# A change to a kernel

A Trainium2 kernel in raw Bass. Each change is traced through the code before it is run; then its result is given, and at the end why.

## The inputs

From the reference program:

~~~python
kernel_name = 'mk_prb_d1_jaxref_r4_3f738c'
~~~

The reference program's inputs, by name, type and shape:

~~~text
L0_attn_hidden_states: float32 [2, 1024, 1024]
L0_attn_q_weight: float32 [1024, 1024]
L0_attn_q_scale: float32 [1024]
L0_attn_k_weight: float32 [256, 1024]
L0_attn_k_scale: float32 [256]
L0_attn_v_weight: float32 [256, 1024]
L0_attn_v_scale: float32 [256]
L0_attn_o_weight: float32 [1024, 1024]
L0_attn_o_scale: float32 [1024]
L0_ffn_gate_w: int32 [1024, 3584]
L0_ffn_gate_z: int32 [8, 3584]
L0_ffn_gate_s: float32 [8, 3584]
L0_ffn_up_w: int32 [1024, 3584]
L0_ffn_up_z: int32 [8, 3584]
L0_ffn_up_s: float32 [8, 3584]
L0_ffn_down_w: int32 [3584, 1024]
L0_ffn_down_z: int32 [28, 1024]
L0_ffn_down_s: float32 [28, 1024]
~~~

## The kernel

This version passes the check below. Parts that the changes do not touch are left out, as marked.

~~~python
import concourse.bass as bass
from concourse import mybir
from contextlib import ExitStack
P = 128
T, H = 2048, 1024
S = 1024
KT = H // P
I = 3584
IT = I // P
PAIRS = IT // 2
D = 32
FQ, FK = 8, 2
NC = T // 512
NX = T // P
EPS = 1e-5
FMAX = 3.4028234663852886e38
XS = 256.0
# ... lines 18 to 25 stand in the diff
RMAX = bass.bass_isa.ReduceOp.max
def round_of(u, kt):
    return 8 * u + kt
def duo_of(u, j, hp):
    return 8 * u + 2 * j + hp
GU_VISITS = 8 * IT
DN_VISITS = 2 * 2 * IT
HALF_VISITS = GU_VISITS + DN_VISITS
TURNS = (1, 2)
def gu_visit(hf, t, g):
    return HALF_VISITS * hf + 16 * (t // 2) + 2 * g + t % 2
def dn_visit(hf, oh, it, s):
    return HALF_VISITS * hf + GU_VISITS + 2 * IT * oh + 2 * it + s
DN_BLOCKS = 2 * (IT // 4)
HALF_BLOCKS = IT + DN_BLOCKS
def gu_block(hf, t):
    return HALF_BLOCKS * hf + t
def dn_block(hf, oh, q):
    return HALF_BLOCKS * hf + IT + (IT // 4) * oh + q
def block_visit(k):
    hf, j = k // HALF_BLOCKS, k % HALF_BLOCKS
    if j < IT:
        return gu_visit(hf, j, KT - 1)
    oh, q = (j - IT) // (IT // 4), (j - IT) % (IT // 4)
    return dn_visit(hf, oh, 4 * q + 3, 1)
class Tally:
    def __init__(self, sem):
        self.sem, self.base, self.n = sem, 0, 0
    def inc(self, ins):
# ... lines 55 to 62 left out
def layer_kernel(nc, x, wq, sq, wk, sk, wv, sv, wo, so, gw, gz, gs, uw, uz, us, dw, dz, ds, out, zscr, wscr, yscr, kscr, vscr, rscr):
# ... lines 64 to 67 left out
    add, sub, mult, amin, amax, iseq = ALU.add, ALU.subtract, ALU.mult, ALU.min, ALU.max, ALU.is_equal
    ctx = ExitStack()
    with ctx:
# ... lines 71 to 74 left out
        xT = sb("xT", [P, 2, 2, KT, S], f16)
# ... lines 76 to 82 left out
        znat = view(zone_b, 12, 3072, i32)[0:IT, :]
        zf16 = view(zone_b, 24, 1536, f16)[0:IT, :]
        bn = view(zone_b, 30, NX * 12).rearrange("p (n c) -> p n c", n=NX)
        wT = view(zone_b, 32, 6144, f16).rearrange("p (k c) -> p k c", k=KT)
# ... lines 87 to 104 left out
        wst = view(zone_b, 72, 512, i32)
# ... lines 106 to 110 left out
        woT = view(zone_b, 32, 4096, f16).rearrange("p (k c) -> p k c", k=KT)
# ... lines 112 to 116 left out
        snat_g = view(zone_b, 0, 1024)[0:IT, :].rearrange("t (g c) -> t g c", g=KT)
        snat_u = view(zone_b, 4, 1024)[0:IT, :].rearrange("t (g c) -> t g c", g=KT)
# ... lines 119 to 131 left out
        id16 = sb("id16", [P, P], f16)
        zone_c = sb("zone_c", [P, 736])
        zst = zone_c[:, 0:512].bitcast(f16).rearrange("p (n c) -> p n c", n=2)
        mrow = zone_c[:, 512:640].bitcast(f16).rearrange("p (n c) -> p n c", n=2)
        tab = zone_c[:, 0:IT * 16].rearrange("p (t m g) -> p t m g", t=IT, m=2)
        dtab = zone_c[:, IT * 16:IT * 24].rearrange("p (t o) -> p t o", t=IT)
        cmx = zone_c[:, IT * 24:IT * 26].rearrange("p (t m) -> p t m", t=IT)
        sm = sb("sm", [P, 274])
        def cols(a, n):
            return sm[:, a:a + n]
        ssum, spar, cc = cols(0, 20), cols(20, 20), cols(40, 20)
        mv = cols(60, 32).rearrange("p (n c) -> p n c", n=NX)
        ve, sd_, rs, t4 = cols(92, 4), cols(96, 4), cols(100, 4), cols(104, 4)
        fl, mark = cols(108, NX), cols(124, NX)
        cm, cmr, fac, gam = cols(140, 3), cols(143, 3), cols(146, 3), cols(149, 1)
        pmx, pmx2, pmr = (cols(190 + 28 * j, 28) for j in range(3))
        pmr2 = cols(60, 28)
        inv = view(zone_b, 12, 448).rearrange("p (t m g) -> p t m g", t=IT, m=2)
        dinv = view(zone_b, 14, 224).rearrange("p (t o) -> p t o", t=IT)
        few = view(zone_b, 15, 448, i32)
        flo = view(zone_b, 17, 64)
        own = view(zone_b, 18, 64)
        ps = ctx.enter_context(nc.psum_tensor("ps", [P, 8, 512], f32))
        def bank16(b):
            return ps[:, b, :].bitcast(f16)
        names = """x_in0 x_in1 x_in2 x_in3 w_in0 w_in1 par_in snat_in znat_in z_out ident sgn_done abs_done wT_pe wT_out
            stat_ok std_ok norm_ok xc_ok xp_ok h_ok l_ok xh_pe xl_pe xh_out xl_out snat_pe z_ok pmx_ok pmr_ok
            cm_ok cmr_ok fac_ok chain
            qkv_pe y_ok r_ok h2_ok lq_ok vr_ok v_pe v_out
# ... lines 161 to 167 stand in the diff
        s = {n: sem(n) for n in names}
        WSRC = [(wq, i * P) for i in range(FQ)] + [(wk, i * P) for i in range(FK)] + [(wv, i * P) for i in range(FK)]
        NW = len(WSRC)
        QKV = [10, 11] + list(range(10))
        block = ctx.enter_context(nc.Block())
        @block.sync
        def _(sp):
            w_sem = [s["w_in0"], s["w_in1"]]
            def load_x(bt):
                for i in range(4 * bt, 4 * bt + 4):
                    b, r0 = i // 8, (i % 8) * P
                    sp.dma_start(xs[:, i, :], x[b, r0:r0 + P, :]).then_inc(s[f"x_in{bt}"], 16)
            def load_w(k):
                if k >= 2:
                    sp.wait_ge(s["sgn_done"], k - 1)
                    sp.wait_ge(s["abs_done"], k - 1)
                src, w0 = WSRC[k]
                sp.dma_start(wraw[:, k % 2, :], src[w0:w0 + P, :]).then_inc(w_sem[k % 2], 16)
            load_x(0)
            load_w(0)
            load_w(1)
            load_x(1)
            for k, (v, n, c0) in enumerate(((sq, FQ, 0), (sk, FK, 8), (sv, FK, 10), (so, FQ, 12))):
                sp.dma_start(spar[:, c0:c0 + n], v.rearrange("(t p) -> p t", p=P),
                             allow_slow_non_contiguous=True).then_inc(s["par_in"], 16)
            for k in range(2, 6):
                load_w(k)
            load_x(2)
            for m, zsrc in enumerate((gz, uz)):
                sp.dma_start(znat[:, m * 1024:(m + 1) * 1024].rearrange("t (g c) -> t g c", g=KT),
                             zsrc.rearrange("g (t c) -> t g c", c=P)).then_inc(s["znat_in"], 16)
            sp.dma_start(znat[:, 2048:3072], dz).then_inc(s["znat_in"], 16)
# ... lines 200 to 204 left out
            sp.wait_ge(s["z_ok"], 1)
            sp.dma_start(zscr.rearrange("t m c -> t (m c)"), zf16).then_inc(s["z_out"], 16)
# ... lines 207 to 227 left out
                             vz[:, 8 * b:8 * b + 8, :, :].rearrange("p g k d -> p g (k d)")).then_inc(s["kv_out"], 16)
            def compact_sums(u):
                sp.wait_ge(s["evd_ok"], u + 1)
                for h in range(4):
                    sp.dma_start(dcp[32 * h:32 * h + 32, u % 2, :],
                                 den[32 * h:32 * h + 1, u % 2, :].rearrange("a (j i) -> a j i", i=16)
                                 ).then_inc(s[f"dc_in{u % 2}"], 16)
            def store_inverse(u):
                sp.wait_ge(s["rc_ok"], u + 1)
                sp.dma_start(rscr[u, :].rearrange("(p i) -> p i", i=16), dcp[:, u % 2, :]).then_inc(s["rs_out"], 16)
            def spread_inverse(u):
                sp.wait_ge(s["rs_out"], 16 * (u + 1))
                for h in range(4):
                    sp.dma_start(den[32 * h:32 * h + 32, u % 2, :], rscr[u, 512 * h:512 * h + 512].partition_broadcast(32)
                                 ).then_inc(s[f"rb_in{u % 2}"], 16)
            sp.wait_ge(s["lq_ok"], 20 + 1)
            sp.wait_ge(s["h2_ok"], 20)
            sp.wait_ge(s["v_out"], 4)
            store_kv(0)
            sp.wait_ge(s["qkv_pe"], 12 * NC)
            sp.wait_ge(s["kv_out"], 32)
            load_k(0)
            load_q(0)
            load_q(1)
            load_v(0)
            load_q(2)
            load_k(1)
            sp.wait_ge(s["lq_ok"], 40 + 1)
            sp.wait_ge(s["h2_ok"], 40)
# ... lines 257 to 299 stand in the diff
                    load_q(u + 3)
                    if u % 2 == 1:
                        if u == 11:
                            sp.wait_ge(s["kv_out"], 64)
                        load_k(u // 2 + 2)
# ... lines 305 to 311 stand in the diff
            wo_sem = [s["wo_in0"], s["wo_in1"]]
            for i in range(FQ):
                if i == 2:
                    store_inverse(UNITS - 1)
                    spread_inverse(UNITS - 1)
                if i >= 2:
                    sp.wait_ge(s["wosgn_ok"], i - 1)
                    sp.wait_ge(s["woabs_ok"], i - 1)
                sp.dma_start(woraw[:, i % 2, :], wo[i * P:(i + 1) * P, :]).then_inc(wo_sem[i % 2], 16)
            def load_block(k):
                hf, j, buf = k // HALF_BLOCKS, k % HALF_BLOCKS, k % RING
                if j < IT:
                    src = wscr[j, 0:2, :, :].rearrange("m p c -> p m c")
                    dst = ring[:, buf, :].rearrange("p (m c) -> p m c", m=2)
                else:
                    oh, q = (j - IT) // (IT // 4), (j - IT) % (IT // 4)
                    src = wscr[4 * q:4 * q + 4, 2, :, 512 * oh:512 * oh + 512].rearrange("t p c -> p t c")
                    dst = ring[:, buf, :].rearrange("p (t c) -> p t c", t=4)
                if k >= RING:
                    sp.wait_ge(s["second_pe"], block_visit(k - RING) + 1)
                sp.dma_start(dst, src).then_inc(s[f"wr_in{buf}"], 16)
            def store_y(ot, m0, b):
                for s2 in range(2):
                    sp.wait_ge(s["acc_ok"], m0 + s2 + 3)
                    sp.nop(nofuse=True)
                    sp.dma_start(yscr[bass.ds(ot, 1), :, b * S + s2 * 512:b * S + s2 * 512 + 512].rearrange("a p c -> p (a c)"),
                                 ro[:, 2 * b + s2, :]).then_inc(s[f"y_out{2 * b + s2}"], 16)
            def load_sums(hf, oh):
                src = yscr[4 * oh:4 * oh + 4, :, hf * S:(hf + 1) * S].rearrange("o p c -> p o c")
                sp.dma_start(sums(hf, oh), src).then_inc(s[f"y_in{2 * hf + oh}"], 16)
            def rows_of(of, hf, n):
                oh, th = n // 2, n % 2
                return of[hf, 512 * th:512 * th + 512, 512 * oh:512 * oh + 512].rearrange("(b p) c -> p b c", p=P)
            def load_rows(hf, n):
                sp.dma_start(rows(hf, n), rows_of(x, hf, n)).then_inc(s[f"xr_in{n % 2}"], 16)
# ... lines 347 to 354 stand in the diff
            load_block(1)
            for b in range(2):
                if b == 1:
                    sp.wait_ge(s["ol_ok"], UNITS)
                    load_block(2)
                    load_block(3)
                with sp.Fori(0, FQ) as ot:
                    store_y(ot, ot * 2 + 16 * b, b)
            for j in range(4):
                sp.wait_ge(s[f"y_out{j}"], 16 * FQ + 16)
            for k in range(RING, gu_block(0, IT - 1) + 1):
                load_block(k)
            for k in range(dn_block(0, 0, 0), dn_block(0, 0, 0) + RING):
                load_block(k)
            for oh in range(2):
                load_sums(0, oh)
            for k in range(dn_block(0, 0, 0) + RING, gu_block(1, 0) + RING):
                load_block(k)
            def turn_rows(j, n):
                sp.wait_ge(s["second_pe"], dn_visit(0, 1, IT - 1, 1) + 1)
                load_rows(0, n)
                load_rows(0, n + 1)
                load_block(gu_block(1, 2 * j + 2))
                load_block(gu_block(1, 2 * j + 3))
                store_rows(0, n)
                store_rows(0, n + 1)
                sp.wait_ge(s["out_ok"], 16 * (n + 2))
            turn_rows(TURNS[0], 0)
# ... lines 383 to 395 left out
        def _(pool):
            nc.gpsimd.memset(id32[:], 0.0).then_inc(s["ident"], 1)
            nc.gpsimd.memset(id16[:], 0.0).then_inc(s["ident"], 1)
            pool.wait_ge(s["ident"], 2)
            for m in (id32, id16):
                nc.gpsimd.affine_select(out=m[:], in_=m[:], compare_op=ALU.not_equal, fill=1.0, base=0,
                                        pattern=[[-1, P]], channel_multiplier=1).then_inc(s["ident"], 1)
            for bt in range(4):
                for j in range(2):
                    i = 4 * bt + 2 + j
                    pool.wait_ge(s["norm_ok"], 4 * bt + j + 1)
                    nc.gpsimd.tensor_scalar(xs[:, i, :], xs[:, i, :], 64.0, -64.0, amin, amax).then_inc(s["xp_ok"], 1)
            pool.wait_ge(s["cm_ok"], 1)
            nc.gpsimd.partition_all_reduce(cmr, cm, P, RMAX).then_inc(s["cmr_ok"], 1)
            pool.wait_ge(s["qkv_pe"], 12 * NC)
            pool.wait_ge(s["lq_ok"], 10 * NC + 1)
            nc.gpsimd.memset(kst[96:98, :, :], MU).then_inc(s["const_ok"], 1)
            pool.wait_ge(s["const_ok"], 1)
            nc.gpsimd.memset(ones, 1.0).then_inc(s["const_ok"], 1)
            def add_pair(u, j, hp):
                n, e = duo_of(u, j, hp), 16 * u + 4 * j + hp
                pool.wait_ge(s["exp_ok"], e + 3)
                if n >= 3:
                    pool.wait_ge(s["dn_pe"], (n - 3) // 2 + 1)
                nc.gpsimd.tensor_tensor(duo[n % 3], prob[:, e % 8, :], prob[:, (e + 2) % 8, :], add).then_inc(s["sum_ok"], 1)
            def divide(u):
                pool.wait_ge(s[f"rb_in{u % 2}"], 64 * (u // 2 + 1))
                nc.gpsimd.tensor_tensor(num[:, u % 2, :], num[:, u % 2, :], den[:, u % 2, :], mult).then_inc(s["mu_ok"], 1)
            def tail_of(u):
                pool.wait_ge(s["oh_ok"], u + 1)
# ... lines 426 to 438 stand in the diff
                tail_of(u)
            pool.wait_ge(s["pmx_ok"], 1)
            nc.gpsimd.partition_all_reduce(pmr, pmx, P, RMAX).then_inc(s["pmr_ok"], 1)
            pool.wait_ge(s["pmx_ok"], 2)
            nc.gpsimd.partition_all_reduce(pmr2, pmx2, P, RMAX).then_inc(s["pmr_ok"], 1)
            for j in range(4):
                pool.wait_ge(s[f"y_out{j}"], 16 * FQ + 16)
            def split_hidden(hf, t):
                n = IT * hf + t
                pool.wait_ge(s["dve_ok"], gu_visit(hf, t, KT - 1) + 1)
                nc.gpsimd.tensor_copy(hT[:, t, 0, :], sil[:, t % 2, :]).then_inc(s["hi_ok"], 1)
                pool.wait_ge(s["hi_ok"], n + 1)
                nc.gpsimd.tensor_tensor(hT[:, t, 1, :], sil[:, t % 2, :], hT[:, t, 0, :], sub).then_inc(s["lo_ok"], 1)
            def add_attention(hf, oh, s2):
                pool.wait_ge(s["act_ok"], dn_visit(hf, oh, IT - 1, s2) + 1)
                pool.wait_ge(s[f"y_in{2 * hf + oh}"], 16)
                to = sums(hf, oh)[:, 2 * s2, :]
                nc.gpsimd.tensor_tensor(to, to, sil[:, s2, :], add).then_inc(s["add_ok"], 1)
            for hf in range(HALVES):
                for t in range(IT):
                    if hf == 1 and t == 24:
                        pool.wait_ge(s["out_ok"], 16 * 4)
                    split_hidden(hf, t)
                for oh in range(2):
                    for s2 in range(2):
                        add_attention(hf, oh, s2)
        @block.scalar
        def _(act):
            A = nc.scalar.activation
            w_sem = [s["w_in0"], s["w_in1"]]
            def evac_x(i):
                act.wait_ge(s["xh_pe"], i + 1)
                A(xT[:, i // 8, 0, :, (i % 8) * P:(i % 8 + 1) * P], bank16(2 + 2 * (i % 2)).rearrange("p (k c) -> p k c", k=KT),
                  ACT.Copy).then_inc(s["xh_out"], 1)
                act.wait_ge(s["xl_pe"], i + 1)
                A(xT[:, i // 8, 1, :, (i % 8) * P:(i % 8 + 1) * P], bank16(3 + 2 * (i % 2)).rearrange("p (k c) -> p k c", k=KT),
# ... lines 475 to 513 left out
            def head(c, b2, s2, p):
                f = QKV[p]
                act.wait_ge(s["r_ok"], 12 * c + p + 3)
                src, k = (r2[:, p % 2, :], 0 if f < 8 else 1)
                if f < 8:
                    dst = qz[:, bass.ds(b2 * 8 + f, 1), 0, s2 * 512:(s2 + 1) * 512].rearrange("p a c -> p (a c)")
                else:
                    dst = kz[:, bass.ds(b2 * 2 + (f - 8), 1), 0, s2 * 512:(s2 + 1) * 512].rearrange("p a c -> p (a c)")
                act.nop(nofuse=True)
                A(dst, src, ACT.Copy, scale=fac[:, k:k + 1]).then_inc(s["h2_ok"], 1)
            with act.Fori(0, 2) as b2:
                act_qkv(b2, 0)
                act_qkv(b2, 1)
            def exp_step(e):
                act.wait_ge(s["st_pe"], e + 1)
                if e >= 8:
                    u, kt = (e - 8) // 16, (e - 8) % 16 // 2
                    act.wait_ge(s["pv_pe"], round_of(u, kt) + 1)
                    act.wait_ge(s["sum_ok"], duo_of(u, kt // 2, e % 2) + 1)
                A(prob[:, e % 8, :].rearrange("p (a c) -> p a c", a=2), ps[:, 2 + 2 * (e % 2):4 + 2 * (e % 2), :],
                  ACT.Exp, scale=gam[:, 0:1]).then_inc(s["exp_ok"], 1)
            def evacuate_values(u):
                act.wait_ge(s["pv_pe"], round_of(u, 7) + 1)
                if u >= 2:
                    act.wait_ge(s["ol_ok"], u - 1)
                A(num[:, u % 2, :], ps[:, 6, :], ACT.Copy).then_inc(s["ev_ok"], 1)
            def evacuate_sums(u):
                act.wait_ge(s["dn_pe"], 4 * u + 4)
                if u >= 2:
                    act.wait_ge(s["mu_ok"], u - 1)
                A(den[:, u % 2, :], ps[:, 7, :], ACT.Copy).then_inc(s["evd_ok"], 1)
            def head_of(u):
                act.wait_ge(s["mu_ok"], u + 1)
                c0 = 512 * (u % 2)
                A(qz[:, u // 2, 0, c0:c0 + 512], num[:, u % 2, :], ACT.Copy).then_inc(s["oh_ok"], 1)
            act.wait_ge(s["kv_out"], 64)
            exp_step(0)
            exp_step(1)
            for e in range(STEPS):
                u, k = e // 16, e % 16
                if e + 2 < STEPS:
# ... lines 555 to 563 stand in the diff
            head_of(UNITS - 2)
            wo_sem = [s["wo_in0"], s["wo_in1"]]
            for i in range(FQ):
                if i == 4:
                    head_of(UNITS - 1)
                act.wait_ge(wo_sem[i % 2], 16 * (i // 2 + 1))
                if i >= 2:
                    act.wait_ge(s["woT_pe"], i - 1)
                A(wosg[:, i % 2, :], woraw[:, i % 2, :], ACT.Sign).then_inc(s["wosgn_ok"], 1)
            act.wait_ge(s["co_ok"], 1)
            act.sem_inc(s["yo_ok"], 2)
            def act_oproj(ot, m0):
                for s2 in range(2):
                    act.wait_ge(s["o_pe"], m0 + s2 + 1)
                    act.wait_ge(s["acc_ok"], m0 + s2 + 1)
                    act.nop(nofuse=True)
                    A(yo2[:, s2, :], ps[:, s2, :], ACT.Copy,
                      scale=cc[:, bass.ds(ot + 12, 1)]).then_inc(s["yo_ok"], 1)
            for b in range(2):
                with act.Fori(0, FQ) as ot:
                    act_oproj(ot, ot * 2 + 16 * b)
            act.wait_ge(s["acc_ok"], 2 + 32)
            def act_gate(hf, t, g):
                v, s2 = gu_visit(hf, t, g), t % 2
                pair = ps[:, 4 * s2:4 * s2 + 2, :]
                act.wait_ge(s["first_pe"], v + 1)
                if g < KT - 1:
                    A(pair, pair, ACT.Copy, scale=tab[:, t, 0, g:g + 1]).then_inc(s["act_ok"], 1)
                else:
# ... lines 593 to 610 left out
            for hf in range(HALVES):
                for j in range(PAIRS):
                    for g in range(KT):
# ... lines 614 to 620 left out
        def _(dve):
# ... lines 622 to 626 left out
            def weights(bt):
                for k in range(3 * bt, 3 * bt + 3):
                    dve.wait_ge(w_sem[k % 2], 16 * (k // 2 + 1))
                    V.tensor_reduce(ssum[:, k:k + 1], wraw[:, k % 2, :], AX, add,
                                    apply_absolute_value=True).then_inc(s["abs_done"], 1)
                    dve.wait_ge(s["wT_pe"], k + 1)
                    V.tensor_copy(wT[:, :, k * P:(k + 1) * P],
                                  bank16(k % 2).rearrange("p (k c) -> p k c", k=KT)).then_inc(s["wT_out"], 1)
            def statistics(bt):
# ... lines 636 to 644 left out
                V.tensor_scalar(ve, mv[:, b4, 1], EPS, None, add).then_inc(s["stat_ok"], 1)
# ... lines 646 to 649 left out
            def normalise(bt):
# ... lines 651 to 658 left out
                settle()
                ch.inc(V.tensor_scalar(t4, t4, -0.5, 1.5, mult, add))
                settle()
                ch.inc(V.tensor_tensor(rs, rs, t4, mult))
                settle()
                for j in (2, 3, 0, 1):
                    i = 4 * bt + j
                    V.tensor_scalar(xs[:, i, :], xs[:, i, :], mv[:, i, 0:1], rs[:, j:j + 1], sub, mult
                                    ).then_inc(s["norm_ok"], 1)
                for j in range(2):
                    i = 4 * bt + j
                    dve.wait_ge(s["norm_ok"], 4 * bt + j + 3)
                    V.tensor_scalar(xs[:, i, :], xs[:, i, :], 64.0, -64.0, amin, amax).then_inc(s["xc_ok"], 1)
            def row_tails(tiles):
                for i in tiles:
                    dve.wait_ge(s["h_ok"], i + 1)
                    if i >= 2:
                        dve.wait_ge(s["xl_pe"], i - 1)
                    V.scalar_tensor_tensor(lst[:, i % 2, :], xs[:, i, :], fl[:, i:i + 1], hst[:, i % 2, :],
                                           mult, sub).then_inc(s["l_ok"], 1)
            weights(0)
            statistics(0)
            normalise(0)
            for bt in range(4):
                if bt + 1 < 4:
                    weights(bt + 1)
                    statistics(bt + 1)
                row_tails(range(4 * bt, 4 * bt + 2))
                if bt + 1 < 4:
# ... lines 688 to 694 stand in the diff
                ch.inc(V.tensor_scalar(cc[:, a:b], ssum[:, a:b], 1.0 / H, 1e-8, mult, amax))
                settle()
                ch.inc(V.tensor_tensor(cc[:, a:b], cc[:, a:b], spar[:, a:b], mult))
                settle()
                ch.inc(V.tensor_scalar(cc[:, a:b], cc[:, a:b], FMAX, -FMAX, amin, amax))
                settle()
            channel_scales(0, 12)
            ch.inc(V.tensor_scalar(cc[:, 0:12], cc[:, 0:12], 1.0 / XS, None, mult))
            settle()
            for j, (a, b) in enumerate(((0, 8), (8, 10), (10, 12))):
                ins = V.tensor_reduce(cm[:, j:j + 1], cc[:, a:b], AX, amax, apply_absolute_value=True)
                if j < 2:
                    ch.inc(ins)
                else:
                    ins.then_inc(s["cm_ok"], 1)
            dve.wait_ge(s["cmr_ok"], 1)
            ch.inc(V.tensor_scalar(cmr, cmr, 1e-30, None, amax))
            settle()
            ch.inc(V.reciprocal(fac, cmr))
            ch.inc(V.tensor_tensor(gam, cmr[:, 0:1], cmr[:, 1:2], mult))
            settle()
            ch.inc(V.tensor_scalar(gam, gam, (256.0 * 1024.0 / QB) ** 2 / float(D) ** 0.5, None, mult))
            V.tensor_scalar(fac, fac, QB / (256.0 * 1024.0), None, mult).then_inc(s["fac_ok"], 1)
            def guard(y, r, f):
                ch.inc(V.tensor_scalar(r, y, 1e6, -1e6, amin, amax))
                ch.inc(V.tensor_scalar(f, y, 0.0, 0.0, mult, iseq))
                settle()
                dve.nop(nofuse=True)
                return V.copy_predicated(r, f, y)
# ... lines 724 to 726 left out
            def dve_qkv(b2, s2):
                c = 2 * b2 + s2
                for p in range(12):
# ... lines 730 to 733 left out
                    dst = rv2[:, p, :] if p < 2 else r2[:, p % 2, :]
                    guard(y2[:, p % 2, :], dst, fin).then_inc(s["r_ok"], 1)
                    if p < 2:
                        dve.wait_ge(s["r_ok"], 12 * c + p + 3)
                        V.tensor_scalar(dst, dst, fac[:, 2:3], None, mult).then_inc(s["vr_ok"], 1)
                    if p >= 3:
                        tail(c, b2, s2, p - 1)
                    if p == 7:
                        for fv in range(2):
                            dve.wait_ge(s["v_pe"], 2 * c + fv + 1)
                            src = ps[:, 6 + fv, :].rearrange("p (t g d) -> p g t d", t=4, g=4)
                            to = vz[:, bass.ds(b2 * 8 + fv * 4, 4), 4 * s2:4 * s2 + 4, :]
                            dve.nop(nofuse=True)
                            V.tensor_copy(to, src).then_inc(s["v_out"], 1)
                tail(c, b2, s2, 11)
            def tail(c, b2, s2, p):
                f = QKV[p]
                dve.wait_ge(s["h2_ok"], 10 * c + p - 1)
                k = 0 if f < 8 else 1
                z, f0 = (qz, b2 * 8 + f) if f < 8 else (kz, b2 * 2 + (f - 8))
                hd = z[:, bass.ds(f0, 1), 0, s2 * 512:(s2 + 1) * 512].rearrange("p a c -> p (a c)")
                to = z[:, bass.ds(f0, 1), 1, s2 * 512:(s2 + 1) * 512].rearrange("p a c -> p (a c)")
                V.scalar_tensor_tensor(to, r2[:, p % 2, :], fac[:, k:k + 1], hd, mult, sub).then_inc(s["lq_ok"], 1)
            with dve.Fori(0, 2) as b2:
                ch.enter(ch0, b2, 48)
                dve_qkv(b2, 0)
                dve_qkv(b2, 1)
                assert ch.n == 48
            ch.leave(ch0 + 24 * NC)
            def row_max(i):
                u = i // 16
                if i % 16 == 0 and u >= 2:
                    dve.wait_ge(s["mhl_ok"], u - 1)
                for half in range(2):
                    dve.wait_ge(s["s_pe"], 2 * i + half + 1)
                    V.tensor_reduce(mxs[:, u % 2, half, i % 16:i % 16 + 1], ps[:, half, :], AX, amax).then_inc(s["max_ok"], 1)
            def split_max(u):
                dve.wait_ge(s["max_ok"], 32 * u + 32)
                m = mxs[:, u % 2, 0, :]
                ch.inc(V.tensor_tensor(m, m, mxs[:, u % 2, 1, :], amax))
                settle()
                ch.inc(V.tensor_scalar(mhl[:, 0:16], m, -1.0 / MU, None, mult))
                settle()
                V.scalar_tensor_tensor(mhl[:, 16:32], m, -1.0 / MU, mhl[:, 0:16], mult, sub).then_inc(s["mhl_ok"], 1)
# ... lines 778 to 786 stand in the diff
            for i in range(LEAD):
                row_max(i)
                if i == 15:
                    split_max(0)
                if i == 17:
                    copy_rows(0)
            for e in range(STEPS):
# ... lines 794 to 807 stand in the diff
                V.tensor_reduce(ssum[:, 12 + i:13 + i], woraw[:, i % 2, :], AX, add,
                                apply_absolute_value=True).then_inc(s["woabs_ok"], 1)
            invert(UNITS - 1)
            for i in range(2):
                output_magnitude(i)
            for i in range(FQ):
                if i >= 2:
                    output_magnitude(i)
                dve.wait_ge(s["woT_pe"], i + 1)
                V.tensor_copy(woT[:, :, i * P:(i + 1) * P],
                              bank16(2 + i % 2).rearrange("p (k c) -> p k c", k=KT)).then_inc(s["woT_out"], 1)
            dve.wait_ge(s["woabs_ok"], FQ)
            channel_scales(12, 20)
            ch.inc(V.tensor_scalar(fac[:, 2:3], cmr[:, 2:3], 256.0 * 1024.0 / QB, None, mult))
# ... lines 822 to 829 stand in the diff
            settle()
            ch.inc(V.tensor_reduce(cmx, tab, AX, amax, apply_absolute_value=True))
            settle()
            V.tensor_copy(pmx, cmx[:, :, 0]).then_inc(s["pmx_ok"], 1)
            V.tensor_copy(pmx2, cmx[:, :, 1]).then_inc(s["pmx_ok"], 1)
            def limited(table, sizes, wide, mask):
                ch.inc(V.scalar_tensor_tensor(sizes, table, -1.0, table, mult, amax))
                settle()
                ch.inc(V.tensor_tensor(mask, sizes, wide, ALU.is_lt))
                settle()
                dve.nop(nofuse=True)
                ch.inc(V.copy_predicated(table, mask, wide))
                settle()
            flat = tab.rearrange("p t m g -> p (t m) g")
            floor, kept, few2 = flo[:, 0:56], own[:, 0:56], few.rearrange("p (a g) -> p a g", g=KT)
            most = cmx.rearrange("p t m -> p (t m)")
            ch.inc(V.tensor_scalar(floor, most, FLOOR, 1e-36, mult, amax))
            ch.inc(V.tensor_scalar(kept, most, 0.0, None, ALU.not_equal))
            settle()
            limited(flat, inv.rearrange("p t m g -> p (t m) g"), floor.unsqueeze(2).broadcast_to([P, 56, KT]), few2)
            ch.inc(V.reciprocal(inv, tab))
            settle()
            ch.inc(V.tensor_tensor(tab[:, :, :, 0:KT - 1], tab[:, :, :, 0:KT - 1], inv[:, :, :, 1:KT], mult))
            ch.inc(V.tensor_tensor(tab[:, :, :, KT - 1], tab[:, :, :, KT - 1], kept.rearrange("p (t m) -> p t m", m=2), mult))
            dve.wait_ge(s["pmr_ok"], 2)
            ch.inc(V.tensor_tensor(pmr, pmr, pmr2, mult))
            settle()
            ch.inc(V.tensor_scalar(pmr, pmr, XS * XS, 1e-30, mult, amax))
# ... lines 858 to 860 left out
            ch.inc(V.scalar_tensor_tensor(tab[:, :, 1, KT - 1], pmx, 2.0 ** -12, tab[:, :, 1, KT - 1], mult, mult))
# ... lines 862 to 894 left out
            def dve_up(hf, t, g):
# ... lines 896 to 898 left out
                if g < KT - 1:
# ... lines 900 to 904 left out
            def dve_down(hf, oh, it, s2):
# ... lines 906 to 910 left out
                else:
                    dve.wait_ge(s[f"y_in{2 * hf + oh}"], 16)
                    to = sums(hf, oh)[:, 2 * s2 + 1, :].rearrange("p (a c) -> p a c", a=2)
                    V.scalar_tensor_tensor(to, pair, dtab[:, it, o:o + 1], to, mult, add).then_inc(s["dve_ok"], 1)
            def dve_turn(hf, n, s2):
                m, th = 4 * hf + n, n % 2
                dve.wait_ge(s[f"xr_in{n % 2}"], 16 * (n // 2 + 1) if hf == 0 else 16 * 4)
                for b in range(4):
                    i = 8 * hf + 4 * th + b
                    dve.wait_ge(s["turn_pe"], 4 * m + b + 1)
                    V.scalar_tensor_tensor(rows(hf, n)[:, b, :], ps[:, 4 * s2 + b, :], mark[:, i:i + 1], rows(hf, n)[:, b, :],
                                           add, add).then_inc(s["turn_ok"], 1)
            for hf in range(HALVES):
                for j in range(PAIRS):
# ... lines 925 to 927 left out
                    for g in range(KT):
# ... lines 929 to 937 left out
        def _(pe):
# ... lines 939 to 941 left out
            def weight_transposes(bt):
                for k in range(3 * bt, 3 * bt + 3):
# ... lines 944 to 946 left out
                    for t in range(KT):
# ... lines 948 to 950 left out
            for bt in range(4):
                if bt + 1 < 4:
                    weight_transposes(bt + 1)
                for i in range(4 * bt, 4 * bt + 4):
                    for part, st_, ok, done, free in ((0, hst, "h_ok", "xh_pe", "xh_out"),
# ... lines 956 to 959 left out
                        for t in range(KT):
# ... lines 961 to 967 left out
            def pe_qkv(b2, s2):
                c = 2 * b2 + s2
                for p in range(12):
                    f = QKV[p]
                    pe.wait_ge(s["y_ok"], 12 * c + p + 1)
                    for kt in range(KT):
                        for part in range(2):
                            at = (part * KT + kt) * S + s2 * 512
                            last = MM(ps[:, p % 6, :], wT[:, kt, f * P:(f + 1) * P],
                                      xflat[:, bass.ds(b2 * (2 * KT * S) + at, 512)],
                                      start=(kt == 0 and part == 0), stop=(kt == KT - 1 and part == 1))
# ... lines 979 to 1003 left out
            def key_scores(e):
                u, kt, hp = e // 16, e % 16 // 2, e % 2
# ... lines 1006 to 1009 left out
                for a in range(2):
                    last = MM(ps[:, 2 + 2 * (e % 2) + a, :], kst[0:98, u // 2 % 2, kt * P:(kt + 1) * P],
                              qst[0:98, u % 3, 2 * hp + a, :], start=True, stop=True)
                last.then_inc(s["st_pe"], 1)
            def values(u, kt):
                pe.wait_ge(s["exp_ok"], 16 * u + 2 * kt + 2)
                if kt == 0:
                    if u % 2 == 0:
                        pe.wait_ge(s[f"v_in{u // 2 % 2}"], 16 * (u // 4 + 1))
                    if u:
                        pe.wait_ge(s["ev_ok"], u)
                for h in range(4):
                    last = MM(ps[32 * h:32 * h + 32, 6, :], vst[:, u // 2 % 2, kt, :],
                              prob[:, (2 * kt + h // 2) % 8, h % 2 * 512:(h % 2 + 1) * 512], start=(kt == 0), stop=(kt == 7))
                last.then_inc(s["pv_pe"], 1)
            def pair_sums(u, j):
                n = duo_of(u, j, 0)
                pe.wait_ge(s["sum_ok"], n + 2)
                if j == 0:
                    pe.wait_ge(s["mrow_ok"], min(u + 2, UNITS))
                    if u:
                        pe.wait_ge(s["evd_ok"], u)
                for h in range(4):
                    last = MM(ps[32 * h:32 * h + 32, 7, :], ones, duo[(n + h // 2) % 3][:, h % 2 * 512:(h % 2 + 1) * 512],
                              start=(j == 0), stop=(j == 3))
                last.then_inc(s["dn_pe"], 1)
            pe.wait_ge(s["y_ok"], 12 * NC + 6)
            pe.wait_ge(s["v_out"], 2 * NC)
            for i in range(LEAD):
                for half in range(2):
                    row_scores(i, half)
                if i == 17:
                    maxima_rows(0)
                if i == 21:
                    pe.wait_ge(s["const_ok"], 2)
                    key_scores(0)
                    key_scores(1)
            for e in range(STEPS):
                u, k = e // 16, e % 16
                if e + LEAD < STEPS:
                    row_scores(e + LEAD, 0)
                if e + 2 < STEPS:
# ... lines 1052 to 1067 stand in the diff
            pe.wait_ge(s["ev_ok"], UNITS)
            pe.wait_ge(s["evd_ok"], UNITS)
            pe.wait_ge(s["snat_in"], 48)
            for m, nat in enumerate((snat_g, snat_u)):
                for g in range(KT):
                    TR(ps[:, 6, m * 224 + g * IT:m * 224 + (g + 1) * IT], nat[:, g, :], id32[0:IT, 0:IT])
            for o in range(FQ):
                last = TR(ps[:, 7, o * IT:(o + 1) * IT], snat_d[:, o * P:(o + 1) * P], id32[0:IT, 0:IT])
            last.then_inc(s["snat_pe"], 1)
            for i in range(FQ):
                pe.wait_ge(s["wosgn_ok"], i + 1)
                if i >= 2:
                    pe.wait_ge(s["woT_out"], i - 1)
                for t in range(KT):
                    last = TR(bank16(2 + i % 2)[:, t * P:(t + 1) * P], wosg[:, i % 2, t * P:(t + 1) * P], id16[:])
                last.then_inc(s["woT_pe"], 1)
            pe.wait_ge(s["woT_out"], FQ)
            def pe_oproj(ot, m0, b):
                for s2 in range(2):
                    pe.wait_ge(s["yo_ok"], m0 + s2 + 1)
                    pe.nop(nofuse=True)
                    for kt in range(KT):
                        for part in range(2):
                            last = MM(ps[:, s2, :], woT[:, kt, bass.ts(ot, P)],
                                      qz[:, 8 * b + kt, part, s2 * 512:(s2 + 1) * 512],
                                      start=(kt == 0 and part == 0), stop=(kt == KT - 1 and part == 1))
                    last.then_inc(s["o_pe"], 1)
            for b in range(2):
                pe.wait_ge(s["ol_ok"], UNITS // 2 * (b + 1))
# ... lines 1097 to 1140 left out
            for hf in range(HALVES):
                for j in range(PAIRS):
# ... lines 1143 to 1146 left out
                    for g in range(KT):
# ... lines 1148 to 1161 left out
def kernel(**inputs):
# ... lines 1163 to 1175 left out
    args_kv = [nc.dram_tensor("keys", (4, 2, 128, 1024), _mybir.dt.float16, kind="Internal").ap(),
               nc.dram_tensor("values", (16, 128, 256), _mybir.dt.float32, kind="Internal").ap(),
# ... lines 1178 to 1182 left out
~~~

## The check

Each version is built for the chip and then run in the instruction-level simulator with its race detector on. The run must end, and the outputs must be finite and agree with the reference within bounds. A version can fail by a data race, a semaphore race, a deadlock, NaN or inf, wrong values, a read of memory that it has not written, or a refusal by the build. The simulator fills memory that was never written with NaN and refuses most reads of bytes that still belong to an earlier tile.

## Change 1, to the kernel above

~~~diff
--- before.py
+++ after.py
@@ -18,8 +18,8 @@
 QB = 4096.0
 MU = 16384.0
 UNITS, STEPS = 32, 512
-LEAD = 27
-PIECES = 6 * IT
+LEAD = 25
+TILES = 3 * IT
 HALVES = 2
 RING = 4
 FLOOR = 2.0 ** -60
@@ -161,7 +161,7 @@
             kv_out q_in0 q_in1 q_in2 m_in0 m_in1 m_in2 k_in0 k_in1 v_in0 v_in1 const_ok
             s_pe max_ok mhl_ok m_pe mrow_ok st_pe exp_ok pv_pe dn_pe sum_ok ev_ok evd_ok
             dc_in0 dc_in1 rc_ok rs_out rb_in0 rb_in1 mu_ok oh_ok ol_ok
-            piece_in sub_ok wz_out0 wz_out1 wgu_in0 wgu_in1 wd_in evb_ok
+            preset weights wgu_in0 wgu_in1 wd_in evb_ok
             wo_in0 wo_in1 wosgn_ok woabs_ok woT_pe woT_out co_ok o_pe yo_ok ro_ok acc_ok
             y_out0 y_out1 y_out2 y_out3 wr_in0 wr_in1 wr_in2 wr_in3
             first_pe second_pe act_ok dve_ok hi_ok lo_ok add_ok y_in0 y_in1 y_in2 y_in3 xr_in0 xr_in1 turn_pe turn_ok out_ok""".split()
@@ -257,43 +257,25 @@
             sp.wait_ge(s["v_out"], 8)
             store_kv(1)
             load_m(0)
-            def load_piece(p):
-                t, m, j = p // 6, p % 6 // 2, p % 2
-                if m < 2:
-                    src = (gw, uw)[m].rearrange("(g p) i -> p g i", p=P)[:, 4 * j:4 * j + 4, t * P:(t + 1) * P]
-                    dst = wst.rearrange("p (g c) -> p g c", g=4)
-                else:
-                    src, dst = dw[t * P:(t + 1) * P, j * 512:(j + 1) * 512], wst
-                sp.dma_start(dst, src).then_inc(s["piece_in"], 16)
-                sp.dma_start(zst[:, j, :], zscr[t, m, j * 512:(j + 1) * 512].partition_broadcast(P)
-                             ).then_inc(s["piece_in"], 16)
-            def store_piece(p):
-                t, m, j = p // 6, p % 6 // 2, p % 2
-                sp.dma_start(wscr[t, m, :, j * 512:(j + 1) * 512], zst[:, j, :]).then_inc(s[f"wz_out{j}"], 16)
-            def next_piece(p):
-                sp.wait_ge(s["sub_ok"], p + 1)
-                if p + 1 < PIECES:
-                    if p >= 1:
-                        sp.wait_ge(s[f"wz_out{(p + 1) % 2}"], 16 * ((p + 1) // 2))
-                    load_piece(p + 1)
-                store_piece(p)
+            def preset_weights(n):
+                t, m = n // 3, n % 3
+                sp.dma_start(wscr[t, m, :, :], zscr[t, m, :].partition_broadcast(P)).then_inc(s["preset"], 16)
             sp.wait_ge(s["z_out"], 16)
-            load_piece(0)
             for e in range(STEPS):
                 u, k = e // 16, e % 16
-                if e % 3 == 0 and e // 3 < PIECES:
-                    next_piece(e // 3)
+                if e % 6 == 0 and e // 6 < TILES:
+                    preset_weights(e // 6)
                 if u % 2 == 0 and k == 2 and u + 2 < UNITS:
                     if u:
                         sp.wait_ge(s["pv_pe"], round_of(u, 0))
                     load_v(u // 2 + 1)
-                if k == 5 and u:
+                if k == 7 and u:
                     compact_sums(u - 1)
-                if k == 7 and u + 1 < UNITS:
+                if k == 8 and u + 1 < UNITS:
                     load_m(u + 1)
-                if k == 11 and u:
+                if k == 13 and u:
                     store_inverse(u - 1)
-                if k == 13 and u:
+                if k == 15 and u:
                     spread_inverse(u - 1)
                 if k == 14 and u + 3 < UNITS:
                     sp.wait_ge(s["st_pe"], 16 * u + 16)
@@ -305,7 +287,6 @@
             compact_sums(UNITS - 1)
             sp.wait_ge(s["pv_pe"], 8 * UNITS)
             sp.wait_ge(s["dn_pe"], 4 * UNITS)
-            sp.wait_ge(s["sub_ok"], PIECES)
             sp.dma_start(snat_g, gs.rearrange("g (t c) -> t g c", c=P)).then_inc(s["snat_in"], 16)
             sp.dma_start(snat_u, us.rearrange("g (t c) -> t g c", c=P)).then_inc(s["snat_in"], 16)
             sp.dma_start(snat_d, ds).then_inc(s["snat_in"], 16)
@@ -347,8 +328,7 @@
             def store_rows(hf, n):
                 sp.wait_ge(s["turn_ok"], 4 * (4 * hf + n) + 4)
                 sp.dma_start(rows_of(out, hf, n), rows(hf, n)).then_inc(s["out_ok"], 16)
-            for j in range(2):
-                sp.wait_ge(s[f"wz_out{j}"], 16 * (PIECES // 2))
+            sp.wait_ge(s["weights"], 16 * TILES)
             sp.wait_ge(s["woT_pe"], FQ)
             sp.wait_ge(s["woabs_ok"], FQ)
             load_block(0)
@@ -426,13 +406,25 @@
                 c0 = 512 * (u % 2)
                 nc.gpsimd.tensor_tensor(qz[:, u // 2, 1, c0:c0 + 512], num[:, u % 2, :], qz[:, u // 2, 0, c0:c0 + 512], sub
                                         ).then_inc(s["ol_ok"], 1)
+            def add_weights(n):
+                t, m = n // 3, n % 3
+                pool.wait_ge(s["preset"], 16 * (n + 1))
+                if m < 2:
+                    src = (gw, uw)[m].rearrange("(g p) i -> p g i", p=P)[:, :, t * P:(t + 1) * P]
+                    dst = wscr[t, m, :, :].rearrange("p (g c) -> p g c", g=KT)
+                else:
+                    src, dst = dw[t * P:(t + 1) * P, :], wscr[t, m, :, :]
+                nc.gpsimd.dma_start(dst, src, accum_op=add).then_inc(s["weights"], 16)
             for u in range(UNITS):
                 if u >= 2:
                     divide(u - 2)
                 for j in range(4):
                     for hp in range(2):
                         add_pair(u, j, hp)
-                    if u >= 2 and j == 0:
+                        n = duo_of(u, j, hp)
+                        if n % 3 == 2 and n // 3 < TILES:
+                            add_weights(n // 3)
+                    if u >= 2 and j == 2:
                         tail_of(u - 2)
             for u in range(UNITS - 2, UNITS):
                 divide(u)
@@ -555,9 +547,9 @@
                     exp_step(e + 2)
                 if k == 0 and u:
                     evacuate_values(u - 1)
-                if k == 4 and u:
+                if k == 5 and u:
                     evacuate_sums(u - 1)
-                if k == 8 and u >= 2:
+                if k == 7 and u >= 2:
                     head_of(u - 2)
             evacuate_values(UNITS - 1)
             evacuate_sums(UNITS - 1)
@@ -688,7 +680,7 @@
                     normalise(bt + 1)
                 row_tails(range(4 * bt + 2, 4 * bt + 4))
             dve.wait_ge(s["znat_in"], 48)
-            V.tensor_copy(zf16, znat).then_inc(s["z_ok"], 1)
+            V.tensor_scalar(zf16, znat, -1.0, None, mult).then_inc(s["z_ok"], 1)
             dve.wait_ge(s["par_in"], 64)
             dve.wait_ge(s["abs_done"], NW)
             def channel_scales(a, b):
@@ -778,9 +770,6 @@
             def copy_rows(u):
                 dve.wait_ge(s["m_pe"], u + 1)
                 V.tensor_copy(mrow[0:32, u % 2, :], ps[0:32, 7, 0:64].bitcast(f16)).then_inc(s["mrow_ok"], 1)
-            def dequantise(p):
-                dve.wait_ge(s["piece_in"], 32 * (p + 1))
-                V.tensor_tensor(zst[:, p % 2, :], wst, zst[:, p % 2, :], sub).then_inc(s["sub_ok"], 1)
             def invert(u):
                 dve.wait_ge(s[f"dc_in{u % 2}"], 64 * (u // 2 + 1))
                 V.reciprocal(dcp[:, u % 2, :], dcp[:, u % 2, :]).then_inc(s["rc_ok"], 1)
@@ -794,14 +783,12 @@
                 u, k = e // 16, e % 16
                 if e + LEAD < STEPS:
                     row_max(e + LEAD)
-                if k == 4 and u + 1 < UNITS:
+                if k == 6 and u + 1 < UNITS:
                     split_max(u + 1)
-                if k == 6 + 1 and u + 1 < UNITS:
+                if k == 7 and u + 1 < UNITS:
                     copy_rows(u + 1)
-                if k == 10 and u:
+                if k == 12 and u:
                     invert(u - 1)
-                if e % 3 == 0 and e // 3 < PIECES:
-                    dequantise(e // 3)
             wo_sem = [s["wo_in0"], s["wo_in1"]]
             def output_magnitude(i):
                 dve.wait_ge(wo_sem[i % 2], 16 * (i // 2 + 1))
@@ -822,8 +809,6 @@
             settle()
             V.tensor_scalar(cc[:, 12:20], cc[:, 12:20], fac[:, 2:3], None, mult).then_inc(s["co_ok"], 1)
             dve.wait_ge(s["snat_pe"], 1)
-            for j in range(2):
-                dve.wait_ge(s[f"wz_out{j}"], 16 * (PIECES // 2))
             ch.inc(V.tensor_scalar(tab.rearrange("p t m g -> p m g t"),
                                    ps[:, 6, 0:448].rearrange("p (m g t) -> p m g t", m=2, g=KT), 1.0 / XS, None, mult))
             ch.inc(V.tensor_copy(dtab.rearrange("p t o -> p o t"), ps[:, 7, 0:224].rearrange("p (o t) -> p o t", o=FQ)))
@@ -1052,16 +1037,15 @@
                     key_scores(e + 2)
                 if e + LEAD < STEPS:
                     row_scores(e + LEAD, 1)
-                if e % 4 == 0 and e >= 4:
+                if e % 4 == 2:
+                    values(u, k // 2 - 1)
+                elif e % 4 == 0 and e >= 4:
                     t = e - 4
-                    values(t // 16, t % 16 // 2)
                     values(t // 16, t % 16 // 2 + 1)
                     if e >= 8:
-                        t = e - 8
-                        pair_sums(t // 16, t % 16 // 4)
-                elif k == 6 and u + 1 < UNITS:
+                        pair_sums((e - 8) // 16, (e - 8) % 16 // 4)
+                elif k == 7 and u + 1 < UNITS:
                     maxima_rows(u + 1)
-            values(UNITS - 1, 6)
             values(UNITS - 1, 7)
             pair_sums(UNITS - 1, 2)
             pair_sums(UNITS - 1, 3)
~~~

### Trace

1. The hunks in order.
 - Constants: `LEAD` 27→25, and `TILES = 3 * IT` = 84.
 - Names: `piece_in`, `sub_ok`, `wz_out0/1` go; `preset`, `weights` come.
 - SP: the piece loads are replaced by `preset_weights` (zscr→wscr, DRAM). `compact_sums` moves to k 7, `load_m` 8, `store_inverse` 13, `spread_inverse` 15. One `sub_ok` wait goes, and the `wz_out` waits become `weights` 16*TILES.
 - Pool: `add_weights`, an accumulating DMA into wscr; `tail_of` moves to j 2.
 - ACT: `evacuate_sums` moves to k 5, `head_of` to k 7.
 - DVE: zf16 is negated; `dequantise` and the `wz_out` waits go; `split_max` moves to k 6, `invert` to k 12.
 - PE: `values` is split over e%4 2 and 0; `maxima_rows` moves to k 7.

2. `LEAD`. Does every row maximum exist when `split_max(u+1)` runs? It needs `max_ok` for rows through 16u+31. At e = 16u+6, `row_max(e + LEAD)` has just issued row 16u+31. PE has issued both halves of it in its own step 16u+6, before `maxima_rows(u+1)` at k 7. In the prologue the triggers i = 15, 17 and 21 are all below 25. That fits exactly.

3. PE rounds. e=2 gives `values(0, 0)`, e=4 `values(0, 1)`, e=6 (0,2), e=8 (0,3) and `pair_sums(0, 0)`, e=14 (0,6), e=16 (0,7). Middle unit: e=16u+2 gives (u,0), which waits `ev_ok` u. ACT evacuates at k 0 after `pv_pe` 8u, posted by PE at e=16u. Last: e=510 gives (31,6) and the tail gives (31,7), then sums 2 and 3. Every round runs once and in order, so the counts in `round_of` hold.

4. Bank 7. `pair_sums(u-1, 3)` is at e=16u+4, ACT `evacuate_sums(u-1)` at k 5, `maxima_rows(u+1)` at k 7, `pair_sums(u, 0)` at 16u+8 behind `mrow_ok` u+2 and `evd_ok` u. The waits inside `maxima_rows` are left out. Nothing printed shows a conflict: the order evacuate, maxima, copy, sums is the one the old steps had.

5. Can the moved steps form a cycle? SP k 7 waits `evd_ok` u, which follows PE 16u+4. SP k 8 follows DVE `copy_rows` at k 7 if `load_m` waits `mrow_ok`, a line left out. DVE k 12 `invert` needs the k 7 compaction; SP k 13 needs `rc_ok`; SP k 14 needs `st_pe` 16u+16, which PE reaches at 16u+13. Pool `divide(u-2)` needs the spread of SP unit u-1, k 15. ACT k 7 needs that divide. Pool `tail_of` sits after `add_pair(u, 2, 1)`, which needs exp 16u+11, issued after ACT k 7. No cycle shows in the printed lines.

6. Can Pool block on `preset` while SP blocks on Pool? Add i comes after duo 3i+2; preset i is issued at SP step 6i. SP's wait at k 14 of unit u needs exp 16u+13, hence duo 8u+3, hence only adds with 6i ≤ 16u+2, already issued. The last add is i = 83 at duo 251 of 256, the last preset is at e = 498. No deadlock follows.

7. Operands of the add. Source gw is int32 (the old code loaded it into the i32 `wst`), the destination takes f16 data, and the DMA casts and accumulates. The Trainium skill, on DMA, ties both features to the GpSimd queue, and that is the issuer. Shapes: [128, 8, 128] on both sides for m<2, [128, 1024] for dw. Value: −z + w, the old w − z. zf16 is written before `z_out`, so the preset source is ready.

8. Does anything else lose its guard? zst and wst have no printed reader or writer left, so the dropped `wz_out` waits before `tab` lose their purpose. mrow at columns 512:640 overlaps `dtab`, but DVE waits `snat_pe`, which PE issues after the last scores. wscr is read by `load_block` only after `weights` 1344, which is all 84 adds: a whole-total wait.

9. The preset handshake. SP: `sp.dma_start(wscr[t, m, :, :], ...).then_inc(s["preset"], 16)`, with no wait on `preset` or `weights` in SP's loop. Pool: `pool.wait_ge(s["preset"], 16 * (n + 1))`. Can a second preset be in flight when the wait for the first is pending? Step e=0 issues preset 0. For u = 0, e=2 calls `load_v(1)` without the `pv_pe` wait; k 7 `compact_sums` is skipped since u = 0. Step e=6 issues preset 1. Nothing printed between them needs preset 0 to be complete. Pool reaches its wait for 16 only after `add_pair(0, 1, 0)`, duo 2, so SP may have issued both.

10. Is 16 then met only by preset 0? The Trainium skill on DMA semaphores says each engine posts its own +1, and that two DMAs in flight sharing one semaphore let the later one's early completions fill the count before the earlier has landed. Being on the same SP queue gives no completion order there. So 16 can be made of, say, 12 from preset 0 and 4 from preset 1. Add 0 would then read-modify-write wscr rows still being preset.

11. Does a later chain restore the order? In unit u, `evd_ok` u implies `sum_ok` 8u, so Pool has passed adds up to about (8u-1)//3, for u=1 index 1. That trails the newest presets: at e=18 preset 3 is issued, with preset 2 issued at e=12 and add 2 only after duo 8. A middle pair, e=96 and e=102 (u=6, k 0 and 6), has presets 16 and 17; the wait at k 2 is `pv_pe` 48, which does not imply add 16 at duo 50. The overlap recurs throughout.

12. The surrounding discipline: `w_in0/1`, `rb_in0/1`, `v_in0/1`, `q_in0..2`, the removed `wz_out0/1` separate DMAs in flight; shared ones such as `par_in`, `znat_in` and `kv_out` are waited at the full total issued. `preset` is a partial count with later DMAs outstanding, a new form here.

13. Weighing: schedule, PSUM order, operands and values close as far as printed. The one fault is the shared `preset` count, present on the first trip, with a wait that increments of two DMAs can meet. A data race on wscr is its consequence, but the ambiguous wait comes first. The forecast is a semaphore race, with some chance that same-queue DMAs are taken as ordered.

Verdict before the run: it fails with a semaphore race (chance of passing: 27 in 100).

### Result

The version was refused by the build.

~~~text
AssertionError: dma_start(accum_op=add): each DMA descriptor would accumulate 8192 source elements, over the DGE compute engine's limit of 2048 (NEURON_ISA_TPB_DMA_MAX_CCE_ELEMENT); on TRN2 such a descriptor aborts, hangs or returns wrong sums. Pass max_dma_last_dim=8192 (bytes) or smaller to split the rows.
  line 1164, in kernel: layer_kernel(nc, *args, *args_kv)
  line 375, in layer_kernel: @block.gpsimd
  line 426, in _: add_weights(n // 3)
  line 417, in add_weights: nc.gpsimd.dma_start(dst, src, accum_op=add).then_inc(s["weights"], 16)
~~~

## Trying a fix

The message names the DMA in `add_weights`, with 8192 source elements per descriptor against a limit of 2048. The change introduced that accumulating DMA. Its `m < 2` source has runs of `P` = 128 elements. For `m == 2`, first at n = 2, `dw[t * P:(t + 1) * P, :]` and `wscr[t, 2, :, :]` each hold 128 * 1024 = 131072 adjacent elements; likely the rows are merged and cut into 16 pieces of 8192. A repair must bound the piece. 4096 bytes is 1024 int32 or 2048 two-byte elements, within the limit for either side, at the one printed accumulating DMA. The build stopped before the ambiguous `preset` count of steps 9 and 10 could show; each preset must also wait for the earlier ones, so that Pool's partial count has one meaning.

~~~diff
--- before.py
+++ after.py
@@ -260,4 +260,6 @@
             def preset_weights(n):
                 t, m = n // 3, n % 3
+                if n:
+                    sp.wait_ge(s["preset"], 16 * n)
                 sp.dma_start(wscr[t, m, :, :], zscr[t, m, :].partition_broadcast(P)).then_inc(s["preset"], 16)
             sp.wait_ge(s["z_out"], 16)
@@ -415,5 +417,5 @@
                 else:
                     src, dst = dw[t * P:(t + 1) * P, :], wscr[t, m, :, :]
-                nc.gpsimd.dma_start(dst, src, accum_op=add).then_inc(s["weights"], 16)
+                nc.gpsimd.dma_start(dst, src, accum_op=add, max_dma_last_dim=4096).then_inc(s["weights"], 16)
             for u in range(UNITS):
                 if u >= 2:
~~~

The smaller pieces stay under 2048 elements. Preset n is issued only after the 16 * n increments that Pool's earlier waits count, so its own increments cannot be mistaken for theirs. The new SP wait rests only on DMAs already issued, so it adds no cycle, and the total of 1344 on `weights` is unchanged. The remaining risk is more descriptors per add, or a fault in the moved steps that the refusal hid. Chance of passing: 77 in 100.

The patched version passed the check.

The pass confirms the patch: the bound cures the refusal, as the descriptors become shorter, though the patched version was not run on a chip. The new wait changes no descriptor, so the refusal ended through the bound; that the wait is needed rests on the trace, as no run shows the `preset` fault by itself. The new wait gives up any overlap between consecutive presets; the presets and accumulating adds themselves stay. The wait is also not the only way, as "must" suggested: a semaphore for each preset in flight, with a wait before it is used again, would give each count one meaning too. And a piece of 4096 bytes is under 2048 elements only if the bound counts int32; at two bytes per element it is exactly at the limit, which the limit still allows.

## Why change 1 failed

The DMA page of the Trainium skill gives the collective compute unit inside each DMA engine a maximum element count on trn2, so the length of an accumulating descriptor matters as well as its queue and dtypes. Before the change no printed DMA accumulated: the weight pieces were plain copies into `wst`, and `dequantise` did the arithmetic on the Vector engine, where that limit does not apply.

On a chip. The build refuses this version, so no program exists and nothing reaches a chip.

The trace in hindsight. Step 7 went wrong. It took the shape "[128, 1024] for dw", checked the queue, the cast and the matching shapes, and closed without counting the source elements in one descriptor. Step 13 repeated the gap where it said that the operands close and called the `preset` count the one fault.

Steps 9 and 10 hold: a later preset's increment is ordered neither after Pool's wait nor after the increments that this wait counts, so it races. The build stopped before that fault could be run. In the patched version each later preset is issued after SP has waited for `16 * n`, which puts its increments after the counted ones.

Step 11 has a slip: with `sum_ok` at 8u, Pool has surely passed the adds only up to index (8u-4)//3, which is 1 for u=1, while its formula (8u-1)//3 gives 2.

To carry over. When a change introduces an accumulating DMA, count the source elements per descriptor after contiguous rows merge and are split over at most 16 engines (inferred here from 131072 / 16 = 8192), and compare that with the 2048-element limit, besides checking queue, dtype and shape.
